# A change to a kernel

A Trainium2 kernel in raw Bass. Each change is traced through the code before it is run; then its result is given, and at the end why.

## The inputs

From the reference program:

~~~python
kernel_name = 'mk_xattn_ffn_d1_seqx_r8_9f8753'
~~~

The reference program's inputs, by name, type and shape:

~~~text
x: float32 [8, 256, 128]
ctx_512: float32 [8, 1601, 64]
L0_xattn_Wq: float32 [128, 128]
L0_xattn_bq: float32 [128]
L0_xattn_Wk: float32 [64, 128]
L0_xattn_bk: float32 [128]
L0_xattn_Wv: float32 [64, 128]
L0_xattn_bv: float32 [128]
L0_ffn_norm_weight: float32 [128]
L0_ffn_router_w: float32 [8, 128]
L0_ffn_sw1: float32 [128, 512]
L0_ffn_sb1: float32 [512]
L0_ffn_sw2: float32 [512, 128]
L0_ffn_sb2: float32 [128]
L0_ffn_ew1: float32 [8, 128, 512]
L0_ffn_eb1: float32 [8, 512]
L0_ffn_ew2: float32 [8, 512, 128]
L0_ffn_eb2: float32 [8, 128]
~~~

## The kernel

This version passes the check below. Parts that the changes do not touch are left out, as marked.

~~~python
from contextlib import ExitStack
import concourse.bass as bass
from concourse import mybir
F32 = mybir.dt.float32
F32R = mybir.dt.float32r
ALU = mybir.AluOpType
ACT = mybir.ActivationFunctionType
AX = mybir.AxisListType.X
P = 128
def wait(eng, sem, value):
    if not (isinstance(value, int) and value <= 0):
        eng.wait_ge(sem, value)
class Chain:
    def __init__(self, eng, sem):
        self.eng, self.sem, self.base, self.n = eng, sem, 0, 0
    def step(self, ins):
        ins.then_inc(self.sem, 1)
        self.n += 1
        self.eng.wait_ge(self.sem, self.base + self.n)
    def enter(self, i, per_round):
        self.first, self.per_round = self.n, per_round
        self.base = (i - 1) * per_round
    def leave(self, rounds):
        assert self.n == self.first + self.per_round, (self.n - self.first, self.per_round)
        self.base, self.n = 0, self.first + rounds * self.per_round
def xattn_moe_kernel(nc, x, ctx, Wq, bq, Wk, bk, Wv, bv, nw, router_w, sw1, sb1, sw2, sb2,
                     ew1, eb1, ew2, eb2, out):
    B, LQ, D = x.shape
    NK, KD = ctx.shape[1:]
    E, _, H = ew1.shape
    T = B * LQ
    NT = T // P
    HB = H // P
    KT = NK // P
    TAIL = NK - KT * P
    TAILE = TAIL + TAIL % 2
    NKT = KT + 1
    NE = E + 1
    CH = 512
    NC = T // CH
    BLK = NE * HB
    PAIRS = B // 2
    assert D == P and LQ == 2 * P and 2 * KD == P and T % CH == 0 and B % 2 == 0
    GROUPS = [(a, min(a + 4, NKT)) for a in range(0, NKT, 4)]
    NG = len(GROUPS)
    def tile_rows(j):
        return P if j < KT else TAIL
    xt = x.rearrange("b (s p) d -> p (b s) d", p=P)
    ot = out.rearrange("b (s p) d -> p (b s) d", p=P)
    comb_d = nc.dram_tensor("comb_scratch", (E, T), F32, kind="Internal").ap()
    with ExitStack() as st:
        def sb(name, shape, dt=F32, ctx_=None):
            return (ctx_ or st).enter_context(nc.sbuf_tensor(name, shape, dt))
        def sem(name):
            return st.enter_context(nc.semaphore(name))
# ... lines 56 to 60 left out
        ident = sb("ident", [P, P])
# ... lines 62 to 67 left out
        rwTl = sb("rwTl", [P, E], F32R)
        ph1 = ExitStack()
        craw = [sb(f"craw{u}", [P, NKT, KD], F32, ph1) for u in range(2)]
        cnat = [sb(f"cnat{u}", [P, NKT, 2 * KD], F32R, ph1) for u in range(2)]
        cT = [sb(f"cT{u}", [P, KT * P + TAILE], F32R, ph1) for u in range(2)]
        probs = [sb(f"probs{s}", [P, NK + NK % 2], F32, ph1) for s in range(2)]
        pTh = sb("pTh", [P, NKT, LQ], F32R, ph1)
        pTl = sb("pTl", [P, NKT, LQ], F32R, ph1)
        wraw = [sb(f"wraw{u}", [P, 2 * H], F32, ph1) for u in range(2)]
        xn = sb("xn", [P, 2, D], F32, ph1)
        yn = sb("yn", [P, 2, D], F32, ph1)
        xnT = sb("xnT", [P, LQ], F32, ph1)
        qh = [sb(f"qh{u}", [P, LQ], F32R, ph1) for u in range(2)]
        ql = [sb(f"ql{u}", [P, LQ], F32R, ph1) for u in range(2)]
        oT = sb("oT", [P, LQ], F32, ph1)
        st6 = sb("st6", [P, NT, 6], F32, ph1)
        st6b = sb("st6b", [P, 2, 6], F32, ph1)
        mv1 = sb("mv1", [P, NT, 2], F32, ph1)
# ... lines 86 to 96 left out
        rows = sb("rows", [BLK + 4, P], F32, ph1)
        wq_s = sb("wq_s", [P, D], F32, ph1)
        wk_s = sb("wk_s", [KD, D], F32, ph1)
        wv2 = sb("wv2", [P, D], F32, ph1)
        rw_s = sb("rw_s", [E, D], F32, ph1)
        bvB = sb("bvB", [P, D], F32, ph1)
        wqT = sb("wqT", [P, D], F32, ph1)
# ... lines 104 to 125 left out
        ps = st.enter_context(nc.psum_tensor("ps", [P, 8, 512], F32))
        S = ps[:, 0:4, :].rearrange("p a b -> p (a b)")
        PT = [ps[:, 4, :], ps[:, 5, :]]
        PV = ps[:, 6, 0:LQ]
        MI = ps[:, 7, :]
        CT = [ps[:, 6, :], ps[:, 7, :]]
        x_in0, x_in1, setup_in = sem("x_in0"), sem("x_in1"), sem("setup_in")
        ctx_in = [sem("ctx_in0"), sem("ctx_in1")]
        w_in = [sem("w_in0"), sem("w_in1")]
        consts = sem("consts")
        setT, setT_out = sem("setT"), sem("setT_out")
        setM, setM_out = sem("setM"), sem("setM_out")
        c_hi, w_hi = sem("c_hi"), sem("w_hi")
        c_split = sem("c_split")
# ... lines 140 to 142 left out
        ln1, ln2 = sem("ln1"), sem("ln2")
        cT_full, cT_out = sem("cT_full"), sem("cT_out")
        xnT_full, xnT_out = sem("xnT_full"), sem("xnT_out")
        q_full, qh_out, q_out = sem("q_full"), sem("qh_out"), sem("q_out")
        s_done = sem("s_done")
        bias_done = sem("bias_done")
        exp_done = sem("exp_done")
        pt_full, pth_out, ptl_out = sem("pt_full"), sem("pth_out"), sem("ptl_out")
        pv_done, oT_out = sem("pv_done"), sem("oT_out")
        o_done, x1_out = sem("o_done"), sem("x1_out")
        yT_full, yTh_out, yT_out = sem("yT_full"), sem("yTh_out"), sem("yT_out")
# ... lines 154 to 163 left out
        block = st.enter_context(nc.Block())
        @block.sync
        def _(sp):
            def load_ctx(b, u):
                nc.sync.dma_start(craw[u][:, 0:KT, :], ctx[b, 0:KT * P, :].rearrange("(p j) d -> p j d", j=KT)).then_inc(ctx_in[u], 16)
                nc.sync.dma_start(craw[u][0:TAIL, KT, :], ctx[b, KT * P:NK, :]).then_inc(ctx_in[u], 16)
            def load_weights(w1, w2, u):
                nc.sync.dma_start(wraw[u][:, 0:H], w1).then_inc(w_in[u], 16)
                nc.sync.dma_start(wraw[u][:, H:2 * H].rearrange("p (j o) -> p j o", j=HB),
                                  w2.rearrange("(j p) o -> p j o", p=P)).then_inc(w_in[u], 16)
            nc.sync.dma_start(xa[:, 0:4, :], xt[:, 0:4, :]).then_inc(x_in0, 16)
            nc.sync.dma_start(wq_s[:], Wq).then_inc(setup_in, 16)
            nc.sync.dma_start(wk_s[:], Wk).then_inc(setup_in, 16)
            nc.sync.dma_start(rows[0:E * HB, :], eb1.rearrange("e (j p) -> (e j) p", p=P)).then_inc(setup_in, 16)
            nc.sync.dma_start(rows[E * HB:BLK, :], sb1.rearrange("(j p) -> j p", p=P)).then_inc(setup_in, 16)
            for r, v in ((BQ, bq), (BK, bk), (NW, nw), (SB2, sb2)):
                nc.sync.dma_start(rows[r:r + 1, :], v.rearrange("(a p) -> a p", a=1)).then_inc(setup_in, 16)
            nc.sync.dma_start(rw_s[:], router_w).then_inc(setup_in, 16)
            nc.sync.dma_start(wv2[0:KD, :], Wv).then_inc(setup_in, 16)
            nc.sync.dma_start(wv2[KD:P, :], Wv).then_inc(setup_in, 16)
            nc.sync.dma_start(bvB[:], bv.partition_broadcast(P)).then_inc(setup_in, 16)
            nc.sync.dma_start(eb2s[:], eb2).then_inc(setup_in, 16)
            sp.wait_ge(consts, 1)
            load_ctx(0, 0)
            load_ctx(1, 1)
            nc.sync.dma_start(xa[:, 4:NT, :], xt[:, 4:NT, :]).then_inc(x_in1, 16)
            load_weights(sw1, sw2, 0)
            load_weights(ew1[0], ew2[0], 1)
            def batch(b, u, last):
                if not last:
                    wait(sp, c_split, b + 1)
                    load_ctx(b + 2, u)
                if not (last and u == 1):
                    wait(sp, w_split, b + 1)
                    load_weights(ew1[b + 1], ew2[b + 1], u)
            batch(0, 0, False)
            batch(1, 1, False)
            with sp.Fori(1, PAIRS - 1) as i:
                batch(2 * i, 0, False)
                batch(2 * i + 1, 1, False)
            batch(B - 2, 0, True)
            batch(B - 1, 1, True)
            sp.wait_ge(combT_out, 1)
            nc.sync.dma_start(comb_d, combT[:]).then_inc(comb_st, 16)
            sp.wait_ge(comb_st, 16)
            sp.wait_ge(w_split, NE)
            nc.sync.dma_start(cb[:, :, 0:CH], comb_d[:, 0:CH].partition_broadcast(P)).then_inc(cb_in0, 16)
            for c in range(1, NC):
                nc.sync.dma_start(cb[:, :, c * CH:(c + 1) * CH],
                                  comb_d[:, c * CH:(c + 1) * CH].partition_broadcast(P)).then_inc(cb_in1, 16)
            with sp.Fori(0, NC) as c:
                sp.wait_ge(outs_out, c + 1)
                nc.sync.dma_start(ot[:, bass.ts(c, CH // P), :], outs[:]).then_inc(out_st, 16)
            sp.wait_ge(out_st, 16 * NC)
        @block.gpsimd
        def _(pool):
# ... lines 220 to 228 left out
            ch.step(gp.memset(mhalf[:], -0.5))
            def split_ctx(b, k):
                pool.wait_ge(c_hi, b + 1)
                gp.tensor_tensor(cnat[k][:, :, KD:2 * KD], craw[k][:], cnat[k][:, :, 0:KD].bitcast(F32),
                                 ALU.subtract).then_inc(c_split, 1)
            def split_weights(n, e, u):
                pool.wait_ge(w_hi, n + 1)
                gp.tensor_tensor(Wl[:, e, :], wraw[u][:], Wh[:, e, :].bitcast(F32), ALU.subtract).then_inc(w_split, 1)
            def norm1(b):
                wait(pool, xnT_full, b)
                t = bass.ts(b, 2)
                ch.step(gp.tensor_tensor(xn[:], xa[:, t, :], mv1[:, t, 0:1].broadcast_to([P, 2, D]), ALU.subtract))
                gp.tensor_tensor(xn[:], xn[:], rstd1[:, 1, t].unsqueeze(2).broadcast_to([P, 2, D]),
                                 ALU.mult).then_inc(ln1, 1)
                gp.tensor_tensor(xa[:, t, :], xa[:, t, :],
                                 bvB[:].unsqueeze(1).broadcast_to([P, 2, D]), ALU.add).then_inc(xb_out, 1)
# ... lines 245 to 258 left out
            split_ctx(0, 0)
            pool.wait_ge(stats1, 1)
            ch.step(gp.tensor_tensor(rstd1[:, 0, :], mv1[:, :, 1], eps1[:], ALU.add))
            ch.step(gp.tensor_tensor(rstd1[:, 1, :], rstd1[:, 0, :], mhalf[:], ALU.pow))
            pool.wait_ge(setup_in, 16 * 13)
            norm1(0)
            norm1(1)
            def cycle(b, k):
                if not (isinstance(b, int) and b == B - 1):
                    split_ctx(b + 1, 1 - k)
                if not (isinstance(b, int) and b >= B - 2):
                    norm1(b + 2)
                if not (isinstance(b, int) and b < 2):
                    norm2(b - 2)
                split_weights(b, E if isinstance(b, int) and b == 0 else b - 1, k)
            cycle(0, 0)
            cycle(1, 1)
            with pool.Fori(1, PAIRS - 1) as i:
# ... lines 277 to 299 left out
        def _(act):
# ... lines 301 to 307 left out
            def ctx_groups(b, k, gs):
                for g in gs:
                    j0, j1 = GROUPS[g]
                    act.wait_ge(cT_full, NG * b + g + 1)
                    w = (j1 - j0) * P if j1 <= KT else TAILE
                    a.copy(cT[k][:, j0 * P:j0 * P + w], CT[g % 2][:, 0:w]).then_inc(cT_out, 1)
            def queriesT(b):
                act.wait_ge(xnT_full, b + 1)
                a.copy(xnT[:], MI[:, 0:LQ]).then_inc(xnT_out, 1)
            def queries(b, k):
                act.wait_ge(q_full, b + 1)
                a.activation(qh[k][:], MI[:, 0:LQ], ACT.Identity, bias=bqk[:, 0:1]).then_inc(qh_out, 1)
            def ctx_hi(b, k):
                wait(act, ctx_in[k], (b + (2 - k)) * 16)
                wait(act, pv_done, b - 1)
                a.copy(cnat[k][:, :, 0:KD], craw[k][:]).then_inc(c_hi, 1)
            def weights_hi(n, e, u):
                wait(act, w_in[u], (n + (2 - u)) * 16)
                a.copy(Wh[:, e, :], wraw[u][:]).then_inc(w_hi, 1)
            def exps(g, k, s):
                act.wait_ge(bias_done, g + 1)
                a.activation(probs[s][:, 0:1024], S[:, 0:1024], ACT.Exp, bias=nbias[s][:],
                             accum_out=rsum[k][:, s, 0:1]).then_inc(exp_done, 1)
                a.activation(probs[s][:, 1024:NK], S[:, 1024:NK], ACT.Exp, bias=nbias[s][:],
                             accum_out=rsum[k][:, s, 1:2]).then_inc(exp_done, 1)
            def prob_groups(g, s, ns):
                for n in ns:
                    j0, j1 = GROUPS[n]
                    act.wait_ge(pt_full, NG * g + n + 1)
                    r = tile_rows(j1 - 1)
                    a.copy(pTh[0:r, j0:j1, s * P:(s + 1) * P],
                           PT[n % 2][0:r, 0:(j1 - j0) * P].rearrange("p (a b) -> p a b", b=P)).then_inc(pth_out, 1)
            def attn_out(b):
                act.wait_ge(pv_done, b + 1)
                a.copy(oT[:], PV).then_inc(oT_out, 1)
            def normedT(b):
                act.wait_ge(yT_full, b + 1)
                a.activation(xTh[:, bass.ts(b, LQ)], MI[:, 0:LQ], ACT.Copy, scale=cols[:, NW:NW + 1]).then_inc(yTh_out, 1)
            ctx_hi(0, 0)
            ctx_groups(0, 0, range(NG))
            act.wait_ge(bqk_out, 1)
            for b in range(2):
                queriesT(b)
                queries(b, b)
            exps(0, 0, 0)
            def cycle(b, k):
                last = isinstance(b, int) and b == B - 1
                if not last:
                    ctx_hi(b + 1, 1 - k)
                prob_groups(2 * b, 0, (0, 1))
                if not last:
                    ctx_groups(b + 1, 1 - k, (0, 1))
                exps(2 * b + 1, k, 1)
                if not last:
                    ctx_groups(b + 1, 1 - k, (2, 3))
                prob_groups(2 * b, 0, (2, 3))
                prob_groups(2 * b + 1, 1, (0, 1))
                if not last:
                    exps(2 * b + 2, 1 - k, 0)
                more = not (isinstance(b, int) and b >= B - 2)
                prob_groups(2 * b + 1, 1, (2, 3))
                if more:
                    queriesT(b + 2)
                    queries(b + 2, k)
                weights_hi(b, E if isinstance(b, int) and b == 0 else b - 1, k)
                attn_out(b)
                if not (isinstance(b, int) and b < 2):
                    normedT(b - 2)
            cycle(0, 0)
            cycle(1, 1)
            with act.Fori(1, PAIRS - 1) as i:
                cycle(2 * i, 0)
                cycle(2 * i + 1, 1)
            cycle(B - 2, 0)
            cycle(B - 1, 1)
            weights_hi(B, B - 1, 0)
            normedT(B - 2)
            normedT(B - 1)
            act.wait_ge(lg_full, 1)
            a.activation(pr[:].rearrange("p t e -> p (t e)"), MI[:, 0:NT * E], ACT.Exp, scale=-1.0).then_inc(nexp, 1)
            act.wait_ge(combT_full, 1)
            a.copy(combT[:], S[0:E, 0:T]).then_inc(combT_out, 1)
            def relus(c):
                for m in range(BLK):
                    j = m % HB
                    act.wait_ge(up_done, BLK * c + m + 1)
                    wait(act, split_out, BLK * c + m - 1)
                    a.activation(rl[m % 2][:], ps[:, j, :], ACT.Relu, bias=cols[:, B1 + m:B1 + m + 1]).then_inc(relu_out, 1)
# ... lines 396 to 399 left out
        def _(pe):
            mm, tr = nc.tensor.matmul, nc.tensor.transpose
            pe.wait_ge(consts, 2)
            pe.wait_ge(setup_in, 16 * 13)
            tr(ps[:, 0, 0:D], wq_s[:], ident[:]).then_inc(setT, 1)
            tr(ps[:, 1, 0:KD], wk_s[:], ident[0:KD, 0:KD]).then_inc(setT, 1)
            tr(ps[:, 2, 0:BLK + 4], rows[:], ident[0:BLK + 4, 0:BLK + 4]).then_inc(setT, 1)
            tr(ps[:, 3, 0:E], rw_s[:], ident[0:E, 0:E]).then_inc(setT, 1)
            pe.wait_ge(setT_out, 6)
            mm(ps[:, 0, 0:2 * KD + 1], wqT[:], wk2T[:], start=True, stop=True).then_inc(setM, 1)
            mm(ps[:, 1, 0:1], wk2T[:, 0:2 * KD], cols[:, BQ:BQ + 1], start=True, stop=True).then_inc(setM, 1)
            mm(ps[:, 2, 0:1], bqrep[:], cols[:, BK:BK + 1], start=True, stop=True).then_inc(setM, 1)
            def ctx_groups(b, k):
                pe.wait_ge(c_split, b + 1)
                for g, (j0, j1) in enumerate(GROUPS):
                    if g == 0:
                        wait(pe, oT_out, b - 1)
                    elif g == 1 and not (isinstance(b, int) and b == 0):
                        wait(pe, q_out, b + 1)
                        wait(pe, yT_out, b - 3)
                    elif g > 1:
                        pe.wait_ge(cT_out, NG * b + g - 1)
                    for j in range(j0, j1):
                        r = P if j < KT else TAILE
                        last = tr(CT[g % 2][:, (j - j0) * P:(j - j0) * P + r],
                                  cnat[k][0:r, j, :].bitcast(F32), ident[0:r, 0:r])
                    last.then_inc(cT_full, 1)
            def queriesT(b):
                pe.wait_ge(ln1, b + 1)
                wait(pe, x1_out, b - 2)
                wait(pe, q_out, b)
                for s in range(2):
                    last = tr(MI[:, s * P:(s + 1) * P], xn[:, s, :], ident[:])
                last.then_inc(xnT_full, 1)
            def queries(b):
                pe.wait_ge(xnT_out, b + 1)
                mm(MI[:, 0:LQ], wqk[:, 0:2 * KD], xnT[:], start=True, stop=True)
                for s in range(2):
                    last = mm(MI[:, LQ + s:LQ + s + 1], xnT[:, s * P:(s + 1) * P], wqk[:, 2 * KD:2 * KD + 1],
                              start=True, stop=True)
                last.then_inc(q_full, 1)
            def scores(g, b, k, s):
                if s == 0:
                    pe.wait_ge(q_out, b + 1)
                for n, (j0, j1) in enumerate(GROUPS):
                    if n % 2 == 0:
                        wait(pe, exp_done, 2 * g - 1 + n // 2)
                    if s == 0:
                        pe.wait_ge(cT_out, NG * b + n + 1)
                    a0 = j0 * P
                    w = (j1 - j0) * P if j1 <= KT else TAILE
                    mm(S[:, a0:a0 + w], qh[k][:, s * P:(s + 1) * P], cT[k][:, a0:a0 + w], start=True, stop=False)
                    last = mm(S[:, a0:a0 + w], ql[k][:, s * P:(s + 1) * P], cT[k][:, a0:a0 + w], start=False, stop=True)
                    if n % 2 == 1:
                        last.then_inc(s_done, 1)
            def turns(g, s, ns):
                if ns[0] == 0:
                    pe.wait_ge(exp_done, 2 * g + 2)
                for n in ns:
                    j0, j1 = GROUPS[n]
                    wait(pe, ptl_out, NG * g + n - 1)
                    for j in range(j0, j1):
                        r = tile_rows(j)
                        last = tr(PT[n % 2][0:r, (j - j0) * P:(j - j0 + 1) * P],
                                  probs[s][:, j * P:j * P + r], ident[:])
                    last.then_inc(pt_full, 1)
            def attend(b, k, ns):
                for n in ns:
                    j0, j1 = GROUPS[n]
                    pe.wait_ge(ptl_out, NG * (2 * b + 1) + n + 1)
                    if n == 0:
                        wait(pe, oT_out, b)
                        pe.wait_ge(cT_out, ctx_copied(b))
                    for j in range(j0, j1):
                        r = tile_rows(j)
                        mm(PV, cnat[k][0:r, j, :], pTh[0:r, j, :], start=(j == 0), stop=False)
                        last = mm(PV, cnat[k][0:r, j, :], pTl[0:r, j, :], start=False, stop=(j == NKT - 1))
                if ns[-1] == NG - 1:
                    last.then_inc(pv_done, 1)
            def ctx_copied(b):
                return NG * B if isinstance(b, int) and b == B - 1 else NG * (b + 2)
            def project(b):
                pe.wait_ge(oT_out, b + 1)
                wait(pe, yT_out, b - 1)
                for s in range(2):
                    last = mm(MI[:, s * P:(s + 1) * P], oT[:, s * P:(s + 1) * P], wv2[:], start=True, stop=True)
                last.then_inc(o_done, 1)
            def normedT(b, queries_read, projections_read):
                pe.wait_ge(ln2, b + 1)
                pe.wait_ge(q_out, queries_read)
                pe.wait_ge(x1_out, projections_read)
                wait(pe, yT_out, b)
                for s in range(2):
                    last = tr(MI[:, s * P:(s + 1) * P], yn[:, s, :], ident[:])
                last.then_inc(yT_full, 1)
            def router(c):
                t = slice(c * CH, (c + 1) * CH)
                mm(S[0:E, t], rwTh[:], xTh[:, t], start=True, stop=False)
                mm(S[0:E, t], rwTh[:], xTl[:, t], start=False, stop=False)
                return mm(S[0:E, t], rwTl[:], xTh[:, t], start=False, stop=True)
            ctx_groups(0, 0)
            pe.wait_ge(setM_out, 1)
            pe.wait_ge(bqk_out, 1)
            pe.wait_ge(cT_out, NG)
            for b in range(2):
                queriesT(b)
                queries(b)
            scores(0, 0, 0, 0)
            def cycle(b, k):
                first = isinstance(b, int) and b == 0
                last = isinstance(b, int) and b == B - 1
                more = not (isinstance(b, int) and b >= B - 2)
                scores(2 * b + 1, b, k, 1)
                turns(2 * b, 0, (0, 1))
                if not last:
                    ctx_groups(b + 1, 1 - k)
                turns(2 * b, 0, (2, 3))
                if not last:
                    scores(2 * b + 2, b + 1, 1 - k, 0)
                turns(2 * b + 1, 1, (0, 1))
                if not first:
                    project(b - 1)
                turns(2 * b + 1, 1, (2, 3))
                if more:
                    queriesT(b + 2)
                attend(b, k, (0, 1))
                if more:
                    queries(b + 2)
                attend(b, k, (2, 3))
                if not (isinstance(b, int) and b < 2):
                    normedT(b - 2, b + 3 if more else B, b)
            cycle(0, 0)
            cycle(1, 1)
            with pe.Fori(1, PAIRS - 1) as i:
                cycle(2 * i, 0)
                cycle(2 * i + 1, 1)
            cycle(B - 2, 0)
            cycle(B - 1, 1)
            project(B - 1)
            normedT(B - 2, B, B)
            normedT(B - 1, B, B)
            pe.wait_ge(yT_out, B)
            for c in range(NC):
                last = router(c)
# ... lines 544 to 553 left out
            LAG = 3
# ... lines 555 to 608 left out
        def _(dve):
            v = nc.vector
            ch = Chain(dve, dve_chain)
            def stats2(b):
                for s in range(2):
                    last = v.bn_stats(st6b[:, s, :], xa[:, 2 * b + s, :])
                return last
            def moments2():
                for s in range(2):
                    last = v.bn_aggr(mv2[:, s, :], st6b[:, s, :])
                last.then_inc(stats2_out, 1)
# ... lines 620 to 639 left out
            def queries(b, k):
                dve.wait_ge(qh_out, b + 1)
                v.scalar_tensor_tensor(out=ql[k][:], in0=MI[:, 0:LQ], scalar=bqk[:, 0:1], in1=qh[k][:].bitcast(F32),
                                       op0=ALU.add, op1=ALU.subtract)
                v.tensor_scalar(cq[k][:], MI[:, LQ:LQ + 2], bqk[:, 1:2], None, ALU.add).then_inc(q_out, 1)
            def row_max(g, k, s):
                dve.wait_ge(s_done, 2 * g + 1)
                v.tensor_reduce(mx[:, 0:1], S[:, 0:1024], AX, ALU.max)
                dve.wait_ge(s_done, 2 * g + 2)
                ch.step(v.tensor_reduce(mx[:, 1:2], S[:, 1024:NK], AX, ALU.max))
                ch.step(v.scalar_tensor_tensor(out=mx[:, 2:3], in0=mx[:, 0:1], scalar=mx[:, 1:2],
                                               in1=cq[k][:, s:s + 1], op0=ALU.max, op1=ALU.add))
                v.scalar_tensor_tensor(out=nbias[s][:], in0=mx[:, 2:3], scalar=-1.0, in1=cq[k][:, s:s + 1],
                                       op0=ALU.mult, op1=ALU.add).then_inc(bias_done, 1)
            def prob_groups(g, s, ns):
                for n in ns:
                    j0, j1 = GROUPS[n]
                    dve.wait_ge(pth_out, NG * g + n + 1)
                    r = tile_rows(j1 - 1)
                    part = (slice(0, r), slice(j0, j1), slice(s * P, (s + 1) * P))
                    v.tensor_tensor(pTl[part], PT[n % 2][0:r, 0:(j1 - j0) * P].rearrange("p (a b) -> p a b", b=P),
                                    pTh[part].bitcast(F32), ALU.subtract).then_inc(ptl_out, 1)
            def row_sums(b, k):
                dve.wait_ge(exp_done, 4 * b + 4)
                ch.step(v.tensor_tensor(rinv[:, 0, :], rsum[k][:, :, 0], rsum[k][:, :, 1], ALU.add))
                v.reciprocal(rinv[:, 1, :], rinv[:, 0, :]).then_inc(rinv_out, 1)
            def x1(b):
                dve.wait_ge(rinv_out, b + 1)
                dve.wait_ge(xb_out, b + 1)
                dve.wait_ge(o_done, b + 1)
                for s in range(2):
                    last = v.scalar_tensor_tensor(out=xa[:, 2 * b + s, :], in0=MI[:, s * P:(s + 1) * P],
                                                  scalar=rinv[:, 1, s:s + 1], in1=xa[:, 2 * b + s, :],
                                                  op0=ALU.mult, op1=ALU.add)
                last.then_inc(x1_out, 1)
                dve.wait_ge(x1_out, b + 1)
            def normedT(b):
                dve.wait_ge(yTh_out, b + 1)
                t = bass.ts(b, LQ)
                v.scalar_tensor_tensor(out=xTl[:, t], in0=MI[:, 0:LQ], scalar=cols[:, NW:NW + 1],
                                       in1=xTh[:, t].bitcast(F32), op0=ALU.mult, op1=ALU.subtract).then_inc(yT_out, 1)
            for b in range(2):
                queries(b, b)
            row_max(0, 0, 0)
            def cycle(b, k):
                first = isinstance(b, int) and b == 0
                last = isinstance(b, int) and b == B - 1
                later = not (isinstance(b, int) and b < 2)
                if later:
                    wait(dve, ln2, b - 2)
                row_max(2 * b + 1, k, 1)
                if later:
                    moments2()
                prob_groups(2 * b, 0, (0, 1))
                prob_groups(2 * b, 0, (2, 3))
                if not last:
                    row_max(2 * b + 2, 1 - k, 0)
                prob_groups(2 * b + 1, 1, (0, 1))
                if not first:
                    x1(b - 1)
                prob_groups(2 * b + 1, 1, (2, 3))
                if not first:
                    stats2(b - 1)
                if not (isinstance(b, int) and b >= B - 2):
                    queries(b + 2, k)
                row_sums(b, k)
                if later:
                    normedT(b - 2)
            cycle(0, 0)
            cycle(1, 1)
            with dve.Fori(1, PAIRS - 1) as i:
                ch.enter(i, 2 * (4 + 1))
                cycle(2 * i, 0)
                cycle(2 * i + 1, 1)
            ch.leave(PAIRS - 2)
            cycle(B - 2, 0)
            cycle(B - 1, 1)
            dve.wait_ge(ln2, B - 2)
            moments2()
            x1(B - 1)
            ch.step(stats2(B - 1))
            normedT(B - 2)
            dve.wait_ge(ln2, B - 1)
            moments2()
            normedT(B - 1)
            dve.wait_ge(lgT_full, 1)
            v.tensor_copy(lgT[:], S[0:E, 0:T]).then_inc(lgT_out, 1)
            dve.wait_ge(nexp, 1)
# ... lines 728 to 764 left out
            def store(c):
                dve.wait_ge(finT_full, c + 1)
                wait(dve, out_st, 16 * c)
                v.tensor_tensor(outs[:], MI[:].rearrange("p (t d) -> p t d", d=D),
                                xa[:, bass.ts(c, CH // P), :], ALU.add).then_inc(outs_out, 1)
# ... lines 770 to 786 left out
_INS = ['x', 'ctx_512', 'L0_xattn_Wq', 'L0_xattn_bq', 'L0_xattn_Wk', 'L0_xattn_bk', 'L0_xattn_Wv', 'L0_xattn_bv',
        'L0_ffn_norm_weight', 'L0_ffn_router_w', 'L0_ffn_sw1', 'L0_ffn_sb1', 'L0_ffn_sw2', 'L0_ffn_sb2',
        'L0_ffn_ew1', 'L0_ffn_eb1', 'L0_ffn_ew2', 'L0_ffn_eb2']
_OUTS = [((8, 256, 128), 'float32')]
def kernel(**inputs):
# ... lines 792 to 797 left out
    for name in _INS:
        a = _np.ascontiguousarray(inputs[name])
        arrays[f"in_{name}_dram"] = a
        args.append(nc.dram_tensor(f"in_{name}_dram", a.shape, _mybir.dt.from_np(a.dtype), kind="ExternalInput").ap())
    for i, (shape, dtype) in enumerate(_OUTS):
        dt = _mybir.dt.from_np(_np.dtype(dtype))
        args.append(nc.dram_tensor(f"out_{i}_dram", shape, dt, kind="ExternalOutput").ap())
# ... lines 805 to 809 left out
~~~

## The check

Each version is built for the chip and then run in the instruction-level simulator with its race detector on. The run must end, and the outputs must be finite and agree with the reference within bounds. A version can fail by a data race, a semaphore race, a deadlock, NaN or inf, wrong values, a read of memory that it has not written, or a refusal by the build. The simulator fills memory that was never written with NaN and refuses most reads of bytes that still belong to an earlier tile.

## Change 1, to the kernel above

~~~diff
--- before.py
+++ after.py
@@ -68,18 +68,18 @@
         rwTl = sb("rwTl", [P, E], F32R)
         ph1 = ExitStack()
         craw = [sb(f"craw{u}", [P, NKT, KD], F32, ph1) for u in range(2)]
-        cnat = [sb(f"cnat{u}", [P, NKT, 2 * KD], F32R, ph1) for u in range(2)]
+        cpv = [sb(f"cpv{u}", [P, NKT, KD], F32, ph1) for u in range(2)]
+        cnat = sb("cnat", [P, NKT, 2 * KD], F32R, ph1)
         cT = [sb(f"cT{u}", [P, KT * P + TAILE], F32R, ph1) for u in range(2)]
         probs = [sb(f"probs{s}", [P, NK + NK % 2], F32, ph1) for s in range(2)]
-        pTh = sb("pTh", [P, NKT, LQ], F32R, ph1)
-        pTl = sb("pTl", [P, NKT, LQ], F32R, ph1)
+        pT = [sb(f"pT{u}", [P, NKT, LQ], F32, ph1) for u in range(2)]
         wraw = [sb(f"wraw{u}", [P, 2 * H], F32, ph1) for u in range(2)]
         xn = sb("xn", [P, 2, D], F32, ph1)
         yn = sb("yn", [P, 2, D], F32, ph1)
         xnT = sb("xnT", [P, LQ], F32, ph1)
         qh = [sb(f"qh{u}", [P, LQ], F32R, ph1) for u in range(2)]
         ql = [sb(f"ql{u}", [P, LQ], F32R, ph1) for u in range(2)]
-        oT = sb("oT", [P, LQ], F32, ph1)
+        oT = sb("oT", [KD, LQ], F32, ph1)
         st6 = sb("st6", [P, NT, 6], F32, ph1)
         st6b = sb("st6b", [P, 2, 6], F32, ph1)
         mv1 = sb("mv1", [P, NT, 2], F32, ph1)
@@ -97,7 +97,7 @@
         rows = sb("rows", [BLK + 4, P], F32, ph1)
         wq_s = sb("wq_s", [P, D], F32, ph1)
         wk_s = sb("wk_s", [KD, D], F32, ph1)
-        wv2 = sb("wv2", [P, D], F32, ph1)
+        wv_s = sb("wv_s", [KD, D], F32, ph1)
         rw_s = sb("rw_s", [E, D], F32, ph1)
         bvB = sb("bvB", [P, D], F32, ph1)
         wqT = sb("wqT", [P, D], F32, ph1)
@@ -126,11 +126,11 @@
         ps = st.enter_context(nc.psum_tensor("ps", [P, 8, 512], F32))
         S = ps[:, 0:4, :].rearrange("p a b -> p (a b)")
         PT = [ps[:, 4, :], ps[:, 5, :]]
-        PV = ps[:, 6, 0:LQ]
+        PV = ps[0:KD, 6, 0:LQ]
         MI = ps[:, 7, :]
-        CT = [ps[:, 6, :], ps[:, 7, :]]
         x_in0, x_in1, setup_in = sem("x_in0"), sem("x_in1"), sem("setup_in")
         ctx_in = [sem("ctx_in0"), sem("ctx_in1")]
+        cpv_in = [sem("cpv_in0"), sem("cpv_in1")]
         w_in = [sem("w_in0"), sem("w_in1")]
         consts = sem("consts")
         setT, setT_out = sem("setT"), sem("setT_out")
@@ -147,7 +147,8 @@
         s_done = sem("s_done")
         bias_done = sem("bias_done")
         exp_done = sem("exp_done")
-        pt_full, pth_out, ptl_out = sem("pt_full"), sem("pth_out"), sem("ptl_out")
+        pt_full = sem("pt_full")
+        pt0_out, pt1_out = sem("pt0_out"), sem("pt1_out")
         pv_done, oT_out = sem("pv_done"), sem("oT_out")
         o_done, x1_out = sem("o_done"), sem("x1_out")
         yT_full, yTh_out, yT_out = sem("yT_full"), sem("yTh_out"), sem("yT_out")
@@ -164,9 +165,9 @@
         block = st.enter_context(nc.Block())
         @block.sync
         def _(sp):
-            def load_ctx(b, u):
-                nc.sync.dma_start(craw[u][:, 0:KT, :], ctx[b, 0:KT * P, :].rearrange("(p j) d -> p j d", j=KT)).then_inc(ctx_in[u], 16)
-                nc.sync.dma_start(craw[u][0:TAIL, KT, :], ctx[b, KT * P:NK, :]).then_inc(ctx_in[u], 16)
+            def load_keys(dst, b, done):
+                nc.sync.dma_start(dst[:, 0:KT, :], ctx[b, 0:KT * P, :].rearrange("(p j) d -> p j d", j=KT)).then_inc(done, 16)
+                nc.sync.dma_start(dst[0:TAIL, KT, :], ctx[b, KT * P:NK, :]).then_inc(done, 16)
             def load_weights(w1, w2, u):
                 nc.sync.dma_start(wraw[u][:, 0:H], w1).then_inc(w_in[u], 16)
                 nc.sync.dma_start(wraw[u][:, H:2 * H].rearrange("p (j o) -> p j o", j=HB),
@@ -179,23 +180,27 @@
             for r, v in ((BQ, bq), (BK, bk), (NW, nw), (SB2, sb2)):
                 nc.sync.dma_start(rows[r:r + 1, :], v.rearrange("(a p) -> a p", a=1)).then_inc(setup_in, 16)
             nc.sync.dma_start(rw_s[:], router_w).then_inc(setup_in, 16)
-            nc.sync.dma_start(wv2[0:KD, :], Wv).then_inc(setup_in, 16)
-            nc.sync.dma_start(wv2[KD:P, :], Wv).then_inc(setup_in, 16)
+            nc.sync.dma_start(wv_s[:], Wv).then_inc(setup_in, 16)
             nc.sync.dma_start(bvB[:], bv.partition_broadcast(P)).then_inc(setup_in, 16)
             nc.sync.dma_start(eb2s[:], eb2).then_inc(setup_in, 16)
             sp.wait_ge(consts, 1)
-            load_ctx(0, 0)
-            load_ctx(1, 1)
+            load_keys(craw[0], 0, ctx_in[0])
+            load_keys(craw[1], 1, ctx_in[1])
             nc.sync.dma_start(xa[:, 4:NT, :], xt[:, 4:NT, :]).then_inc(x_in1, 16)
             load_weights(sw1, sw2, 0)
             load_weights(ew1[0], ew2[0], 1)
+            load_keys(cpv[0], 0, cpv_in[0])
+            load_keys(cpv[1], 1, cpv_in[1])
             def batch(b, u, last):
                 if not last:
                     wait(sp, c_split, b + 1)
-                    load_ctx(b + 2, u)
+                    load_keys(craw[u], b + 2, ctx_in[u])
                 if not (last and u == 1):
                     wait(sp, w_split, b + 1)
                     load_weights(ew1[b + 1], ew2[b + 1], u)
+                if not (isinstance(b, int) and (b == 0 or b == B - 1)):
+                    wait(sp, pv_done, b)
+                    load_keys(cpv[1 - u], b + 1, cpv_in[1 - u])
             batch(0, 0, False)
             batch(1, 1, False)
             with sp.Fori(1, PAIRS - 1) as i:
@@ -229,7 +234,7 @@
             ch.step(gp.memset(mhalf[:], -0.5))
             def split_ctx(b, k):
                 pool.wait_ge(c_hi, b + 1)
-                gp.tensor_tensor(cnat[k][:, :, KD:2 * KD], craw[k][:], cnat[k][:, :, 0:KD].bitcast(F32),
+                gp.tensor_tensor(cnat[:, :, KD:2 * KD], craw[k][:], cnat[:, :, 0:KD].bitcast(F32),
                                  ALU.subtract).then_inc(c_split, 1)
             def split_weights(n, e, u):
                 pool.wait_ge(w_hi, n + 1)
@@ -260,16 +265,17 @@
             pool.wait_ge(stats1, 1)
             ch.step(gp.tensor_tensor(rstd1[:, 0, :], mv1[:, :, 1], eps1[:], ALU.add))
             ch.step(gp.tensor_tensor(rstd1[:, 1, :], rstd1[:, 0, :], mhalf[:], ALU.pow))
-            pool.wait_ge(setup_in, 16 * 13)
+            pool.wait_ge(setup_in, 16 * 12)
             norm1(0)
+            split_ctx(1, 1)
             norm1(1)
             def cycle(b, k):
-                if not (isinstance(b, int) and b == B - 1):
-                    split_ctx(b + 1, 1 - k)
                 if not (isinstance(b, int) and b >= B - 2):
                     norm1(b + 2)
                 if not (isinstance(b, int) and b < 2):
                     norm2(b - 2)
+                if not (isinstance(b, int) and b >= B - 2):
+                    split_ctx(b + 2, k)
                 split_weights(b, E if isinstance(b, int) and b == 0 else b - 1, k)
             cycle(0, 0)
             cycle(1, 1)
@@ -310,7 +316,7 @@
                     j0, j1 = GROUPS[g]
                     act.wait_ge(cT_full, NG * b + g + 1)
                     w = (j1 - j0) * P if j1 <= KT else TAILE
-                    a.copy(cT[k][:, j0 * P:j0 * P + w], CT[g % 2][:, 0:w]).then_inc(cT_out, 1)
+                    a.copy(cT[k][:, j0 * P:j0 * P + w], PT[g % 2][:, 0:w]).then_inc(cT_out, 1)
             def queriesT(b):
                 act.wait_ge(xnT_full, b + 1)
                 a.copy(xnT[:], MI[:, 0:LQ]).then_inc(xnT_out, 1)
@@ -319,8 +325,8 @@
                 a.activation(qh[k][:], MI[:, 0:LQ], ACT.Identity, bias=bqk[:, 0:1]).then_inc(qh_out, 1)
             def ctx_hi(b, k):
                 wait(act, ctx_in[k], (b + (2 - k)) * 16)
-                wait(act, pv_done, b - 1)
-                a.copy(cnat[k][:, :, 0:KD], craw[k][:]).then_inc(c_hi, 1)
+                wait(act, cT_full, NG * b)
+                a.copy(cnat[:, :, 0:KD], craw[k][:]).then_inc(c_hi, 1)
             def weights_hi(n, e, u):
                 wait(act, w_in[u], (n + (2 - u)) * 16)
                 a.copy(Wh[:, e, :], wraw[u][:]).then_inc(w_hi, 1)
@@ -330,13 +336,13 @@
                              accum_out=rsum[k][:, s, 0:1]).then_inc(exp_done, 1)
                 a.activation(probs[s][:, 1024:NK], S[:, 1024:NK], ACT.Exp, bias=nbias[s][:],
                              accum_out=rsum[k][:, s, 1:2]).then_inc(exp_done, 1)
-            def prob_groups(g, s, ns):
+            def prob_groups(b, k, ns):
                 for n in ns:
                     j0, j1 = GROUPS[n]
-                    act.wait_ge(pt_full, NG * g + n + 1)
+                    act.wait_ge(pt_full, NG * (2 * b + 1) + n + 1)
                     r = tile_rows(j1 - 1)
-                    a.copy(pTh[0:r, j0:j1, s * P:(s + 1) * P],
-                           PT[n % 2][0:r, 0:(j1 - j0) * P].rearrange("p (a b) -> p a b", b=P)).then_inc(pth_out, 1)
+                    a.copy(pT[k][0:r, j0:j1, P:2 * P],
+                           PT[n % 2][0:r, 0:(j1 - j0) * P].rearrange("p (a b) -> p a b", b=P)).then_inc(pt1_out, 1)
             def attn_out(b):
                 act.wait_ge(pv_done, b + 1)
                 a.copy(oT[:], PV).then_inc(oT_out, 1)
@@ -345,34 +351,35 @@
                 a.activation(xTh[:, bass.ts(b, LQ)], MI[:, 0:LQ], ACT.Copy, scale=cols[:, NW:NW + 1]).then_inc(yTh_out, 1)
             ctx_hi(0, 0)
             ctx_groups(0, 0, range(NG))
+            ctx_hi(1, 1)
             act.wait_ge(bqk_out, 1)
-            for b in range(2):
-                queriesT(b)
-                queries(b, b)
+            queriesT(0)
+            queries(0, 0)
+            queriesT(1)
+            queries(1, 1)
             exps(0, 0, 0)
             def cycle(b, k):
+                first = isinstance(b, int) and b == 0
                 last = isinstance(b, int) and b == B - 1
-                if not last:
-                    ctx_hi(b + 1, 1 - k)
-                prob_groups(2 * b, 0, (0, 1))
+                more = not (isinstance(b, int) and b >= B - 2)
                 if not last:
                     ctx_groups(b + 1, 1 - k, (0, 1))
                 exps(2 * b + 1, k, 1)
                 if not last:
                     ctx_groups(b + 1, 1 - k, (2, 3))
-                prob_groups(2 * b, 0, (2, 3))
-                prob_groups(2 * b + 1, 1, (0, 1))
+                prob_groups(b, k, (0, 1))
                 if not last:
                     exps(2 * b + 2, 1 - k, 0)
-                more = not (isinstance(b, int) and b >= B - 2)
-                prob_groups(2 * b + 1, 1, (2, 3))
+                prob_groups(b, k, (2, 3))
                 if more:
                     queriesT(b + 2)
+                    ctx_hi(b + 2, k)
                     queries(b + 2, k)
-                weights_hi(b, E if isinstance(b, int) and b == 0 else b - 1, k)
-                attn_out(b)
+                weights_hi(b, E if first else b - 1, k)
                 if not (isinstance(b, int) and b < 2):
                     normedT(b - 2)
+                if not first:
+                    attn_out(b - 1)
             cycle(0, 0)
             cycle(1, 1)
             with act.Fori(1, PAIRS - 1) as i:
@@ -381,6 +388,7 @@
             cycle(B - 2, 0)
             cycle(B - 1, 1)
             weights_hi(B, B - 1, 0)
+            attn_out(B - 1)
             normedT(B - 2)
             normedT(B - 1)
             act.wait_ge(lg_full, 1)
@@ -400,7 +408,7 @@
         def _(pe):
             mm, tr = nc.tensor.matmul, nc.tensor.transpose
             pe.wait_ge(consts, 2)
-            pe.wait_ge(setup_in, 16 * 13)
+            pe.wait_ge(setup_in, 16 * 12)
             tr(ps[:, 0, 0:D], wq_s[:], ident[:]).then_inc(setT, 1)
             tr(ps[:, 1, 0:KD], wk_s[:], ident[0:KD, 0:KD]).then_inc(setT, 1)
             tr(ps[:, 2, 0:BLK + 4], rows[:], ident[0:BLK + 4, 0:BLK + 4]).then_inc(setT, 1)
@@ -409,24 +417,25 @@
             mm(ps[:, 0, 0:2 * KD + 1], wqT[:], wk2T[:], start=True, stop=True).then_inc(setM, 1)
             mm(ps[:, 1, 0:1], wk2T[:, 0:2 * KD], cols[:, BQ:BQ + 1], start=True, stop=True).then_inc(setM, 1)
             mm(ps[:, 2, 0:1], bqrep[:], cols[:, BK:BK + 1], start=True, stop=True).then_inc(setM, 1)
-            def ctx_groups(b, k):
-                pe.wait_ge(c_split, b + 1)
-                for g, (j0, j1) in enumerate(GROUPS):
+            def ctx_groups(b, gs):
+                for g in gs:
+                    j0, j1 = GROUPS[g]
                     if g == 0:
-                        wait(pe, oT_out, b - 1)
-                    elif g == 1 and not (isinstance(b, int) and b == 0):
-                        wait(pe, q_out, b + 1)
-                        wait(pe, yT_out, b - 3)
-                    elif g > 1:
-                        pe.wait_ge(cT_out, NG * b + g - 1)
+                        pe.wait_ge(c_split, b + 1)
+                    if isinstance(b, int) and (b == 0 or b == 1 and g < 2):
+                        wait(pe, cT_out, NG * b + g - 1)
+                    elif g < 2:
+                        pe.wait_ge(pt1_out, NG * (b - 1) - 1 + g)
+                    else:
+                        pe.wait_ge(pt0_out, NG * (b - 1) + g + 1)
                     for j in range(j0, j1):
                         r = P if j < KT else TAILE
-                        last = tr(CT[g % 2][:, (j - j0) * P:(j - j0) * P + r],
-                                  cnat[k][0:r, j, :].bitcast(F32), ident[0:r, 0:r])
+                        last = tr(PT[g % 2][:, (j - j0) * P:(j - j0) * P + r],
+                                  cnat[0:r, j, :].bitcast(F32), ident[0:r, 0:r])
                     last.then_inc(cT_full, 1)
             def queriesT(b):
                 pe.wait_ge(ln1, b + 1)
-                wait(pe, x1_out, b - 2)
+                wait(pe, x1_out, b - 3)
                 wait(pe, q_out, b)
                 for s in range(2):
                     last = tr(MI[:, s * P:(s + 1) * P], xn[:, s, :], ident[:])
@@ -452,37 +461,40 @@
                     last = mm(S[:, a0:a0 + w], ql[k][:, s * P:(s + 1) * P], cT[k][:, a0:a0 + w], start=False, stop=True)
                     if n % 2 == 1:
                         last.then_inc(s_done, 1)
-            def turns(g, s, ns):
-                if ns[0] == 0:
-                    pe.wait_ge(exp_done, 2 * g + 2)
+            def turns(b, k, s, ns):
+                mine, other = (pt0_out, pt1_out) if s == 0 else (pt1_out, pt0_out)
                 for n in ns:
                     j0, j1 = GROUPS[n]
-                    wait(pe, ptl_out, NG * g + n - 1)
+                    if n % 2 == 0:
+                        pe.wait_ge(exp_done, 2 * (2 * b + s) + n // 2 + 1)
+                    if n >= 2:
+                        pe.wait_ge(mine, NG * b + n - 1)
+                    elif not (isinstance(b, int) and b == B - 1):
+                        pe.wait_ge(cT_out, NG * (b + 1) + 2 * s + n + 1)
+                    else:
+                        pe.wait_ge(other, NG * (b + s) - 1 + n)
                     for j in range(j0, j1):
                         r = tile_rows(j)
                         last = tr(PT[n % 2][0:r, (j - j0) * P:(j - j0 + 1) * P],
                                   probs[s][:, j * P:j * P + r], ident[:])
                     last.then_inc(pt_full, 1)
-            def attend(b, k, ns):
-                for n in ns:
-                    j0, j1 = GROUPS[n]
-                    pe.wait_ge(ptl_out, NG * (2 * b + 1) + n + 1)
-                    if n == 0:
-                        wait(pe, oT_out, b)
-                        pe.wait_ge(cT_out, ctx_copied(b))
-                    for j in range(j0, j1):
-                        r = tile_rows(j)
-                        mm(PV, cnat[k][0:r, j, :], pTh[0:r, j, :], start=(j == 0), stop=False)
-                        last = mm(PV, cnat[k][0:r, j, :], pTl[0:r, j, :], start=False, stop=(j == NKT - 1))
-                if ns[-1] == NG - 1:
+            def attend(b, k, j0, j1):
+                if j0 == 0:
+                    pe.wait_ge(pt0_out, NG * (b + 1))
+                    pe.wait_ge(pt1_out, NG * (b + 1))
+                    pe.wait_ge(cpv_in[k], (b + 2 - k) * 16)
+                    wait(pe, oT_out, b)
+                for j in range(j0, j1):
+                    r = tile_rows(j)
+                    last = mm(PV, cpv[k][0:r, j, :], pT[k][0:r, j, :], start=(j == 0), stop=(j == NKT - 1))
+                if j1 == NKT:
                     last.then_inc(pv_done, 1)
-            def ctx_copied(b):
-                return NG * B if isinstance(b, int) and b == B - 1 else NG * (b + 2)
             def project(b):
                 pe.wait_ge(oT_out, b + 1)
-                wait(pe, yT_out, b - 1)
+                wait(pe, yT_out, b)
+                wait(pe, q_out, min(b + 3, B) if isinstance(b, int) else b + 3)
                 for s in range(2):
-                    last = mm(MI[:, s * P:(s + 1) * P], oT[:, s * P:(s + 1) * P], wv2[:], start=True, stop=True)
+                    last = mm(MI[:, s * P:(s + 1) * P], oT[:, s * P:(s + 1) * P], wv_s[:], start=True, stop=True)
                 last.then_inc(o_done, 1)
             def normedT(b, queries_read, projections_read):
                 pe.wait_ge(ln2, b + 1)
@@ -497,37 +509,48 @@
                 mm(S[0:E, t], rwTh[:], xTh[:, t], start=True, stop=False)
                 mm(S[0:E, t], rwTh[:], xTl[:, t], start=False, stop=False)
                 return mm(S[0:E, t], rwTl[:], xTh[:, t], start=False, stop=True)
-            ctx_groups(0, 0)
+            ctx_groups(0, range(NG))
             pe.wait_ge(setM_out, 1)
             pe.wait_ge(bqk_out, 1)
-            pe.wait_ge(cT_out, NG)
             for b in range(2):
                 queriesT(b)
                 queries(b)
-            scores(0, 0, 0, 0)
+                if b == 0:
+                    scores(0, 0, 0, 0)
             def cycle(b, k):
                 first = isinstance(b, int) and b == 0
                 last = isinstance(b, int) and b == B - 1
                 more = not (isinstance(b, int) and b >= B - 2)
+                def attend_before(j0, j1):
+                    if not first:
+                        attend(b - 1, 1 - k, j0, j1)
                 scores(2 * b + 1, b, k, 1)
-                turns(2 * b, 0, (0, 1))
                 if not last:
-                    ctx_groups(b + 1, 1 - k)
-                turns(2 * b, 0, (2, 3))
+                    ctx_groups(b + 1, (0, 1))
+                attend_before(0, 3)
+                turns(b, k, 0, (0, 1))
+                attend_before(3, 4)
+                turns(b, k, 0, (2, 3))
+                attend_before(4, 5)
+                if not last:
+                    ctx_groups(b + 1, (2, 3))
+                attend_before(5, 7)
                 if not last:
                     scores(2 * b + 2, b + 1, 1 - k, 0)
-                turns(2 * b + 1, 1, (0, 1))
-                if not first:
-                    project(b - 1)
-                turns(2 * b + 1, 1, (2, 3))
+                turns(b, k, 1, (0, 1))
+                attend_before(7, 9)
                 if more:
                     queriesT(b + 2)
-                attend(b, k, (0, 1))
+                turns(b, k, 1, (2, 3))
+                attend_before(9, 10)
                 if more:
                     queries(b + 2)
-                attend(b, k, (2, 3))
+                attend_before(10, 11)
                 if not (isinstance(b, int) and b < 2):
-                    normedT(b - 2, b + 3 if more else B, b)
+                    normedT(b - 2, b + 3 if more else B, b - 1)
+                if not first:
+                    attend_before(11, NKT)
+                    project(b - 1)
             cycle(0, 0)
             cycle(1, 1)
             with pe.Fori(1, PAIRS - 1) as i:
@@ -535,8 +558,9 @@
                 cycle(2 * i + 1, 1)
             cycle(B - 2, 0)
             cycle(B - 1, 1)
+            attend(B - 1, 1, 0, NKT)
+            normedT(B - 2, B, B - 1)
             project(B - 1)
-            normedT(B - 2, B, B)
             normedT(B - 1, B, B)
             pe.wait_ge(yT_out, B)
             for c in range(NC):
@@ -651,14 +675,13 @@
                                                in1=cq[k][:, s:s + 1], op0=ALU.max, op1=ALU.add))
                 v.scalar_tensor_tensor(out=nbias[s][:], in0=mx[:, 2:3], scalar=-1.0, in1=cq[k][:, s:s + 1],
                                        op0=ALU.mult, op1=ALU.add).then_inc(bias_done, 1)
-            def prob_groups(g, s, ns):
+            def prob_groups(b, k, ns):
                 for n in ns:
                     j0, j1 = GROUPS[n]
-                    dve.wait_ge(pth_out, NG * g + n + 1)
+                    dve.wait_ge(pt_full, NG * 2 * b + n + 1)
                     r = tile_rows(j1 - 1)
-                    part = (slice(0, r), slice(j0, j1), slice(s * P, (s + 1) * P))
-                    v.tensor_tensor(pTl[part], PT[n % 2][0:r, 0:(j1 - j0) * P].rearrange("p (a b) -> p a b", b=P),
-                                    pTh[part].bitcast(F32), ALU.subtract).then_inc(ptl_out, 1)
+                    v.tensor_copy(pT[k][0:r, j0:j1, 0:P],
+                                  PT[n % 2][0:r, 0:(j1 - j0) * P].rearrange("p (a b) -> p a b", b=P)).then_inc(pt0_out, 1)
             def row_sums(b, k):
                 dve.wait_ge(exp_done, 4 * b + 4)
                 ch.step(v.tensor_tensor(rinv[:, 0, :], rsum[k][:, :, 0], rsum[k][:, :, 1], ALU.add))
@@ -678,50 +701,46 @@
                 t = bass.ts(b, LQ)
                 v.scalar_tensor_tensor(out=xTl[:, t], in0=MI[:, 0:LQ], scalar=cols[:, NW:NW + 1],
                                        in1=xTh[:, t].bitcast(F32), op0=ALU.mult, op1=ALU.subtract).then_inc(yT_out, 1)
-            for b in range(2):
-                queries(b, b)
+            queries(0, 0)
             row_max(0, 0, 0)
+            queries(1, 1)
             def cycle(b, k):
-                first = isinstance(b, int) and b == 0
-                last = isinstance(b, int) and b == B - 1
                 later = not (isinstance(b, int) and b < 2)
-                if later:
-                    wait(dve, ln2, b - 2)
                 row_max(2 * b + 1, k, 1)
                 if later:
+                    x1(b - 2)
+                if not (isinstance(b, int) and b == 0):
+                    row_sums(b - 1, 1 - k)
+                if later:
+                    ch.step(stats2(b - 2))
+                    wait(dve, ln2, b - 2)
+                prob_groups(b, k, (0,))
+                if later:
                     moments2()
-                prob_groups(2 * b, 0, (0, 1))
-                prob_groups(2 * b, 0, (2, 3))
-                if not last:
+                prob_groups(b, k, (1, 2, 3))
+                if not (isinstance(b, int) and b == B - 1):
                     row_max(2 * b + 2, 1 - k, 0)
-                prob_groups(2 * b + 1, 1, (0, 1))
-                if not first:
-                    x1(b - 1)
-                prob_groups(2 * b + 1, 1, (2, 3))
-                if not first:
-                    stats2(b - 1)
                 if not (isinstance(b, int) and b >= B - 2):
                     queries(b + 2, k)
-                row_sums(b, k)
                 if later:
                     normedT(b - 2)
             cycle(0, 0)
             cycle(1, 1)
             with dve.Fori(1, PAIRS - 1) as i:
-                ch.enter(i, 2 * (4 + 1))
+                ch.enter(i, 2 * (4 + 2))
                 cycle(2 * i, 0)
                 cycle(2 * i + 1, 1)
             ch.leave(PAIRS - 2)
             cycle(B - 2, 0)
             cycle(B - 1, 1)
-            dve.wait_ge(ln2, B - 2)
-            moments2()
-            x1(B - 1)
-            ch.step(stats2(B - 1))
-            normedT(B - 2)
-            dve.wait_ge(ln2, B - 1)
-            moments2()
-            normedT(B - 1)
+            for b in (B - 2, B - 1):
+                x1(b)
+                if b == B - 2:
+                    row_sums(B - 1, 1)
+                ch.step(stats2(b))
+                dve.wait_ge(ln2, b)
+                moments2()
+                normedT(b)
             dve.wait_ge(lgT_full, 1)
             v.tensor_copy(lgT[:], S[0:E, 0:T]).then_inc(lgT_out, 1)
             dve.wait_ge(nexp, 1)
~~~

### Trace

1. Hunks in order.
   - Buffers: `cnat` becomes single, `cpv[2]` (F32) is new, `pTh`/`pTl` become `pT[2]`, `oT` has KD rows, `wv2` becomes `wv_s`.
   - PSUM: PV is bank 6 with KD rows; CT is gone and its transposes move to PT, banks 4 and 5.
   - Semaphores: `cpv_in[2]`, `pt0_out` and `pt1_out` added; `pth_out` and `ptl_out` removed.
   - SP: `load_keys`, one setup DMA fewer, `cpv` loads behind `pv_done`.
   - Pool: `split_ctx` moves two batches ahead, setup count 12.
   - ACT: `prob_groups` handles half s=1 only, `ctx_hi` waits on `cT_full`, `attn_out` runs one batch late.
   - PE: new waits in `ctx_groups`, `turns`, `attend`, `project`; `attend(b-1)` is spread over cycle b; `project(b-1)` moves to the cycle's end.
   - DVE: `prob_groups` copies half s=0; `x1`, `row_sums` and `stats2` come later; 12 chain steps per round.

2. Space and operands. Per key tile, two `cnat` cost 2·128·4 bytes; now one `cnat` plus two `cpv` cost 128·4 + 2·64·4 + 0, the same. Two `pT` equal `pTh` plus `pTl`. PV is an F32 matmul, cpv [r,64] against pT [r,256], giving 64×256 in one bank. Projection contracts 64 rows of `oT` and `wv_s`. The Trainium skill's PSUM page limits an output to 512 fp32 columns, which holds. No Pool or DMA operand is in PSUM.

3. First writes. `cpv[0:r]` and `pT[0:r]` are read only up to `tile_rows(j)`; the DMAs fill rows 0:TAIL of tile KT, and the copies use the same r. Setup DMAs: Wq, Wk, eb1, sb1, four rows, router, Wv, bv, eb2 make 12, matching `16 * 12`.

4. Single `cnat`. Can `ctx_hi(1,1)` overwrite batch 0? It waits `cT_full` 4, so all four transposed groups are done, and those needed `c_split` 1. For b+2 the wait is `NG*(b+2)`, covering `ctx_groups(b+1)`. The low half is written after `c_hi`. Closed.

5. Banks 4 and 5, with NG = 4. Batch 0 groups 2 and 3 wait `cT_out` 1, 2. Batch 1 groups 0, 1 wait 3, 4. `turns(0,..,0)` waits `cT_out` 5, 6, then `pt0_out` 1, 2. `ctx_groups(1,(2,3))` waits `pt0_out` 3, 4. `turns(0,..,1)` waits `cT_out` 7, 8, then `pt1_out` 1, 2. `ctx_groups(2,(0,1))` waits `pt1_out` 3, 4. At b=7, `turns` waits `pt1_out` 27, 28, then `pt0_out` 31, 32. Each is exactly the previous occupant's copy. `pt_full` gives 8 per batch: DVE waits 8b+n+1, ACT 8b+4+n+1, as PE issues them.

6. `cpv` and `pT`. Batch 0 waits `cpv_in[0]` 32, batch 1 `cpv_in[1]` 32, batch 2 `cpv_in[0]` 64. The reload of `cpv[1-u]` with b+1 waits `pv_done` b, so `attend(b-1)` has finished. `pT[k]` is rewritten after `pt_full` of batch b, which PE issues after `attend(b-2)`; `project(b-2)` in between also waited on that `pv_done` through `oT_out`.

7. DVE. Steps per cycle: 4 in `row_max`, 1 in `row_sums`, 1 `stats2`, so 12 per round, as `ch.enter` says. `x1(b-2)` reads `rinv` before `row_sums(b-1)` rewrites it, and ends on a wait for `x1_out`. `rsum[1-k]` is read by a stepped operation before `row_max(2b+2)` releases `exps(2b+2)`. In the prologue `row_max(0)` reads `cq[0]` after `s_done`, which needs `q_out` 1.

8. Deadlock. ACT cycle b ends with `normedT(b-2)` then `attn_out(b-1)`; PE ends with `normedT(b-2)`, last `attend(b-1)`, then `project(b-1)`. The orders agree. SP's `pv_done` b comes from PE cycle b, which needs no later SP load. At the tail `attend(7)`, `normedT(6)`, `project(7)`, `normedT(7)` match ACT and the DVE loop. `norm2` is partly left out; its call keeps its batch number.

9. Bank 7 (MI). Tenants in cycle b, in order: `queriesT(b+2)`, `queries(b+2)`, `normedT(b-2)`, `project(b-1)`. `queriesT(b+2)` waits `x1_out` b-1 and `q_out` b+2; both cover its predecessors. For b ≥ 2, `normedT(b-2, b+3 ...)` waits `q_out` b+3, so `queries(b+2)` has been read by DVE, and `project` then waits `yT_out` b-1.

10. What guards `project` when no `normedT` runs before it? In cycle 1, `if not (isinstance(b, int) and b < 2)` skips it. `more` holds, so `queries(3)` is issued: the fourth query, whose DVE read raises `q_out` to 4. Then `project(0)` waits `oT_out` 1, `yT_out` 0 (skipped) and `wait(pe, q_out, min(b + 3, B) ...)` = 3. Value 3 comes from `queries(2)`, and `queriesT(3)` already waited for it. One increment is missing.

11. Does `oT_out` 1 supply the order? ACT in cycle 1 runs `queries(3, 1)`, `weights_hi(1,0,1)`, then `attn_out(0)`. So ACT's read of MI precedes `oT_out` 1. DVE's read does not: `queries(3)` waits `qh_out` 4, then does `in0=MI[:, 0:LQ]` and raises `q_out` to 4. After `qh_out` 4, ACT waits only `w_in[1]` 32 (initial load) and `pv_done` 1. `pv_done` 1 comes from the last `attend(0)` piece; pieces with j0 ≠ 0 wait on nothing, and the first piece needed only batch 0 copies and the initial load of `cpv[0]`. No path leads from DVE's `queries(3)` to `project(0)`.

12. Overlap: `project(0)` writes `MI[:, 0:256]` while DVE may still be reading the same columns for `ql[1]` and columns 256:258 of the same bank for `cq[1]`. The skill's PSUM page says a TensorE write and a VectorE access to one bank and quadrant at once are a collision that hardware does not arbitrate. By time, DVE will probably read first, so values may come out right; the order is still unsupplied.

13. Later cycles: b=2 has `normedT(0, 5, 1)` before `project(1)`, closing it. b=6 and 7 wait `q_out` 8 there. The tail has no later queries. Only cycle 1 is open.

14. Weighing: space, counts, PT banks, key buffers and the tail close. The one fault is PE `project(0)` against DVE `queries(3)` on bank 7, unordered on every schedule because `q_out` 3 is one short. The forecast is that the race detector reports it in cycle 1, before any wrong value is compared.

Verdict before the run: it fails with a data race (chance of passing: 10 in 100).

### Result

The version failed with a data race.

~~~text
PsumBankConflict: PSUM bank conflict (core 0): PE WRITE(ps) and the earlier DVE READ(ps) both use PSUM bank 7, partitions 0-31, and nothing orders them: the earlier instruction is DVE instruction #78 and engine PE is only synchronized with DVE instructions through #76.
Prior Instruction I-2893 : DVE TensorScalarPtr out=[dt.float32@cq1_set:[[2, 128], [1, 2]]] in=[dt.float32@ps_set+3840:[[4096, 128], [1, 2]], dt.float32@bqk_set+1:[[2, 128], [1, 1]]] op0=AluOpType.add reverse0=False op1=AluOpType.bypass reverse1=False apply_transpose=False is_tensor_scalar_addr=False is_scalar_tensor_tensor=False is_tensor_tensor_scan=False negate_second_output=False  update:S[q_out]++1
Current Instruction I-1435 :  PE Matmult wait:S[q_out]>=3 out=[dt.float32@ps_set+3584:[[4096, 128], [1, 128]]] in=[dt.float32@wv_s_set:[[128, 64], [1, 128]], dt.float32@oT_set:[[256, 64], [1, 128]]] start_tensor_calc=True stop_tensor_calc=True tile_size=(64, 128) tile_position=(0, 0) 
~~~

## Trying a fix

Steps 10 and 11 found this. DVE #78 is the `cq1` add of `queries(3)`, which raises `q_out` to 4. PE's `project(0)` waits `q_out` 3 and knows DVE only through #76. A repair has to supply count 4, so `project(b)` needs `b + 4`, capped at B.

~~~diff
--- before.py
+++ after.py
@@ -493,5 +493,5 @@
                 pe.wait_ge(oT_out, b + 1)
                 wait(pe, yT_out, b)
-                wait(pe, q_out, min(b + 3, B) if isinstance(b, int) else b + 3)
+                wait(pe, q_out, min(b + 4, B) if isinstance(b, int) else b + 4)
                 for s in range(2):
                     last = mm(MI[:, s * P:(s + 1) * P], oT[:, s * P:(s + 1) * P], wv_s[:], start=True, stop=True)
~~~

`project(0)` now waits for the fourth `q_out`, raised by the very read in the message. In the loop, cycle b asks for b + 3, already required by `normedT`, and the cap stays 8. No deadlock is added: DVE and ACT reach `queries(3)` before anything that depends on `project(0)`. The other printed waits on banks 4 to 7 recount correctly. What remains is a fault in left-out lines or the reused phase-1 space. Chance of passing: 88 in 100.

The patched version passed the check.

The pass confirms that waiting for the fourth `q_out` closes the reported conflict and shows no second fault in the simulator; the patched version was not run on a chip. The patch cures the fault. It adds an order only before `project(0)`: in cycles 2 to 7 `normedT` has already waited for the same count, and the tail's `project(7)` stays capped at 8. Nothing of the change is given up.

## Why change 1 failed

The deciding rule, from the message, is that accesses by two engines to the same partitions of one PSUM bank, here partitions 0-31 of bank 7, need an order. The original kernel called `project(b - 1)` before `queriesT(b + 2)`, and `ctx_groups(b + 1, ...)` had already waited `q_out` b + 2, enough there. A chip has the same gap: the Trainium skill's PSUM page says a TensorE write and a VectorE read of one bank and quadrant at once collide, unarbitrated.

The trace in hindsight. The forecast was right. Steps 10 and 11 decided it, and both hold. The message names the engines and the bank that they named. Step 12's "DVE will probably read first" is a guess about timing that no run on a chip tested. Step 8 leaned on `norm2`, whose body is not printed. The patched version differs from the failing one in this wait alone, so the closures of steps 2 to 9 and 13 agree with its pass in the simulator.

To carry over. When a change moves a PSUM writer behind another tenant of its bank, recount its semaphore wait against the last tenant's final read, especially in the first cycles where a step that carried the order is skipped.
